# A change to a kernel

A Trainium2 kernel in raw Bass. Each change is traced through the code before it is run; then its result is given, and at the end why.

## The inputs

The reference program's inputs, by name, type and shape:

~~~text
x: float32 [16, 256, 256]
ctx_1024: float32 [16, 256, 256]
L0_xattn_igate_kernel: float32 [768, 8]
L0_xattn_igate_bias: float32 [8]
L0_xattn_fgate_kernel: float32 [768, 8]
L0_xattn_fgate_bias: float32 [8]
L0_xattn_outnorm_weight: float32 [8, 32]
L0_ffn_w12: float32 [8, 1024, 256]
L0_ffn_w3: float32 [8, 256, 512]
L0_ffn_gate_w: float32 [8, 256]
~~~

## The kernel

This version passes the check below. Parts that the changes do not touch are left out, as marked.

~~~python
from contextlib import ExitStack
import numpy as np
import concourse.bass as bass
from concourse import mybir
ALU = mybir.AluOpType
ACT = mybir.ActivationFunctionType
AX = mybir.AxisListType
F32 = mybir.dt.float32
F32R = mybir.dt.float32r
BF16 = mybir.dt.bfloat16
F16 = mybir.dt.float16
I32 = mybir.dt.int32
U32 = mybir.dt.uint32
P = 128
B, S, E = 16, 256, 256
NH, DH = 8, 32
NE, HID = 8, 512
TOPK = 2
NC = S // P
# ... lines 20 to 22 left out
DV = DH + 1
WIDE = 3
# ... lines 25 to 35 stand in the diff
NX = 4
KS = float(DH) ** -0.5
# ... lines 38 to 44 left out
LEAD = 4
# ... lines 46 to 49 left out
def wait(eng, sem, value):
    if isinstance(value, int) and value <= 0:
        return
    eng.wait_ge(sem, value)
class Steps:
    def __init__(self, eng, sem, base):
        self.eng, self.sem, self.base, self.n = eng, sem, base, 0
    def then(self, ins):
        ins.then_inc(self.sem, 1)
        self.n += 1
        self.eng.wait_ge(self.sem, self.base + self.n)
def build(nc, x, ctx, ctxv, ctxT, gkq, gkk, gkv, ibias, fbias, onw, w12T, w3T, gateT, ident, lgc, rmc, trib, iota, pairsT, listT, slots0, floors, out):
# ... lines 62 to 64 left out
    table = nc.dram_tensor("token_table", (ROWS, ROW), F32).ap()
# ... lines 66 to 73 left out
    with ExitStack() as stack:
# ... lines 75 to 80 left out
        bank = [weighs[:, 0, :], weighs[:, 1, :], dots[:, 0, :], dots[:, 1, :]]
# ... lines 82 to 85 left out
        tri = sb("tri", [P, 2, P], BF16)
# ... lines 87 to 91 left out
        index = sb("index", [P, TILES], U32)
# ... lines 93 to 95 left out
        onwb = sb("onwb", [P, NH, DH])
        X = [sb(f"x3_{i}", [P, NC, NH, DH]) for i in range(2)]
        TOT = [sb(f"tot{i}", [P, NC * NH, DV]) for i in range(2)]
        X2N = [sb(f"x2n{i}", [P, NC, E]) for i in range(2)]
        X2T = sb("x2t", [P, NC * NK, P])
        wabs, wden, least, mu, var, z, lnz, sc = (
# ... lines 102 to 107 left out
        SQ = sb("sq", [P, NC * NH, DH])
# ... lines 109 to 143 left out
        a.close()
        r = ExitStack()
# ... lines 146 to 169 stand in the diff
        def pad(name, w):
            sb(name, [P, w], on=f)
# ... lines 172 to 200 left out
        abs_ready, log_ready, g_ready, dcol_ready, cols_psum, cols_ready, fm_ready = sems(
# ... lines 202 to 207 left out
        in3, inv3, inx, x_out, row_out = two("in3"), two("inv3"), two("inx"), two("x_out"), two("row_out")
# ... lines 209 to 212 left out
        o0_taken, o1_taken, post_steps, cen_ready, sq_ready = sems(
            "o0_taken", "o1_taken", "post_steps", "cen_ready", "sq_ready")
        z_ready, z_log, nb_ready, sc_ready, mix_steps, x2_ready = sems(
            "z_ready", "z_log", "nb_ready", "sc_ready", "mix_steps", "x2_ready")
        late_steps, var3_log, rstd3, x2n_ready = sems("late_steps", "var3_log", "rstd3", "x2n_ready")
        x2t_psum, x2t_ready, score_psum, score_ready = sems(
            "x2t_psum", "x2t_ready", "score_psum", "score_ready")
        route_consts, slots_in, r_steps, r_diff, r_exp, r_ones, r_ranks, rank_taken = sems(
            "route_consts", "slots_in", "r_steps", "r_diff", "r_exp", "r_ones", "r_ranks", "rank_taken")
        slots_ready, pairs_ready, placed, row_ready, list_in, list_psum, tables, may_add = sems(
            "slots_ready", "pairs_ready", "placed", "row_ready", "list_in", "list_psum", "tables", "may_add")
        y_added, w3_in = two("y_added"), two("w3_in")
        xg_in = [sem(f"xg_in_{i}") for i in range(NX)]
        xt_psum, xh_ready, xl_ready, up_ready, sg_ready, hd_ready = sems(
            "xt_psum", "xh_ready", "xl_ready", "up_ready", "sg_ready", "hd_ready")
# ... lines 228 to 234 stand in the diff
            with eng.Fori(UNROLLED // NX, TILES // NX) as it:
                for x in range(NX):
                    step(it * NX + x, x)
            for x in range(NX):
                step(TILES // NX * NX + x, x)
        def has(b, back):
            return 0 <= b - back < B
# ... lines 242 to 256 left out
        def group(g):
            lo, hi = GROUPS[g]
            return NC * lo, NC * (hi - lo), TOPK * NC * lo
        def three_parts(eng, ops, src, rows_, counter, base_, lo, hi):
            for q in range(lo, hi):
                from_ = src[rows_, :] if q == 0 else rest[rows_, 0, q - 1, :]
# ... lines 263 to 270 left out
        def _(sp):
# ... lines 272 to 375 left out
            def load_w3(j, i):
                wait(sp, w3l_ready, j - 1)
                e = sp.value_load(etab[0:1, bass.ds(j, 1)], min_val=0, max_val=NE - 1)
                sp.dma_start(W3[i][:], w3T[:, bass.ds(e * (KH * E), KH * E)]).then_inc(w3_in[i], 16)
            def order(j, o):
                at = sp.value_load(clear[0:1, bass.ds(j, 1)], min_val=16, max_val=16 * TILES)
                sp.wait_ge(y_added[1 - o], at)
                sp.sem_inc(may_add, 1)
# ... lines 384 to 386 left out
            sp.wait_ge(tables, 1)
            load_w3(0, 0)
# ... lines 389 to 395 stand in the diff
                    sp.sem_inc(may_add, 1)
                elif j < 3:
                    sp.wait_ge(y_added[1 - j % 2], 16)
# ... lines 399 to 404 stand in the diff
                    order(it * 2 + o, o)
            for j in range((TILES - 2) // 2 * 2, TILES):
# ... lines 407 to 409 left out
            for i in range(2):
                sp.wait_ge(x_out[i], 16 * (B // 2))
                sp.wait_ge(row_out[i], 16 * (B // 2))
        @block.scalar
        def _(act):
# ... lines 415 to 485 left out
            def near(b):
                act.wait_ge(pv_group, NC * b + 1)
                wait(act, x2_ready, b - 1)
                nc.scalar.copy(TOT[b % 2][:, 0:NH, :].rearrange("p h d -> p (h d)"),
                               bank[4][:, 0:NH * DV]).then_inc(o0_taken, 1)
            def state(b, i):
                act.wait_ge(kv_psum, b + 1)
                wait(act, inter_ready, b - 1)
                for j in range(HG):
                    lo, hi = j * DH, (j + 1) * DH
                    kv = bank[6][lo:hi, 0:NG * HG * DV].rearrange("p (n j d) -> p n j d", n=NG, j=HG)
                    nc.scalar.mul(KVB[i][lo:hi, :, j, :], kv[:, :, j, :], KS).then_inc(kvb_ready, 1)
            def turned(b):
# ... lines 499 to 507 stand in the diff
            def head_scales(b):
                act.wait_ge(z_ready, b + 1)
# ... lines 510 to 512 left out
                nc.scalar.activation(sc[:], lnz[:], ACT.Exp, scale=-0.5).then_inc(sc_ready, 1)
            def normal_rows(b):
# ... lines 515 to 520 stand in the diff
                ins.then_inc(x2n_ready, 1)
            def store_rows(b):
                i = b % 2
                act.wait_ge(x2n_ready, b + 1)
                act.dma_start(out_t[b], X[i][:].rearrange("p c h d -> p c (h d)")).then_inc(x_out[i], 16)
                act.dma_start(table_t[b], X2N[i][:]).then_inc(row_out[i], 16)
# ... lines 527 to 547 left out
            def odds(g):
                nt = group(g)[1]
                act.wait_ge(r_diff, g + 1)
                nc.scalar.activation(ex[:, 0:nt], diff[:, 0:nt], ACT.Exp).then_inc(r_exp, 1)
            weights(0, 0)
            for b in range(B):
# ... lines 554 to 557 left out
                if has(b, 3):
                    turned(b - 3)
                weights(b, 1)
# ... lines 561 to 586 stand in the diff
                if b == B - 1:
# ... lines 588 to 590 left out
            def expert(j, x):
# ... lines 592 to 608 left out
                    nc.scalar.copy(W3H[i][:], W3[i][:]).then_inc(w3h_ready, 1)
# ... lines 610 to 618 stand in the diff
                    row_scales(B - 2)
# ... lines 620 to 630 left out
                if j == 7:
                    turned(B - 1)
                if j == 9:
                    odds(len(GROUPS) - 1)
            near(B - 1)
            piece_high(B - 1, last_hi)
            act.wait_ge(xt_psum, 1)
            nc.scalar.copy(XH[0][:].rearrange("p k s -> p (k s)"), bank[4][:, 0:E]).then_inc(xh_ready, 1)
            expert_tiles(act, expert)
        @block.vector
        def _(dve):
# ... lines 642 to 648 left out
            v.tensor_tensor(gc[:], gk[:], gv[:], ALU.add).then_inc(gc_ready, 1)
# ... lines 650 to 669 left out
            def preactivation(part):
                rows_ = (AHEAD, REST)[part]
                st = Steps(dve, pair_dve, 1 + K2 * part)
# ... lines 673 to 684 left out
            def maxima(part):
                rows_ = (AHEAD, REST)[part]
                st = Steps(dve, pair_dve, 1 + K2 * part)
# ... lines 688 to 692 left out
            def columns(part, from_):
                lo, hi = ((0, LEAD * NH), (LEAD * NH, B * NH))[part]
# ... lines 695 to 712 left out
            routing = Steps(dve, r_steps, 0)
            J, DUMMY, E32 = listc[:, 0:1], listc[:, 1:2], listc[:, 2:2 + NE]
            def te(t, nt):
                return t[:, 0:nt * NE].rearrange("p (t e) -> p t e", e=NE)
            def experts(nt):
                return io[:].unsqueeze(1).broadcast_to([P, nt, NE])
            def largest(g, k):
                c0, nt, _ = group(g)
                src = te(s2, nt) if k else scores[:, c0:c0 + nt, :]
                best = (m1, m2)[k]
                onehot = te(oh[:, k * nt * NE:(k + 1) * nt * NE], nt)
                def over_e(t):
                    return t[:, 0:nt].unsqueeze(2).broadcast_to([P, nt, NE])
                if k == 0:
# ... lines 727 to 735 stand in the diff
                c0, nt, _ = group(g)
                W = nt * NE
                v.tensor_tensor(diff[:, 0:nt], m2[:, 0:nt], m1[:, 0:nt], ALU.subtract).then_inc(r_diff, 1)
                routing.then(v.tensor_tensor(abf[:, 0:W], oh[:, 0:W], oh[:, W:2 * W], ALU.add))
                routing.then(v.tensor_reduce(fresh[:], te(abf, nt).rearrange("p t e -> p e t"), AX.X, ALU.add))
                if g:
# ... lines 742 to 755 stand in the diff
                routing.then(v.tensor_reduce(slotf[:, 0:TOPK * nt],
                                             prod[:, 0:2 * W].rearrange("p (t e) -> p t e", e=NE), AX.X, ALU.add))
                v.tensor_copy(slot[:, k0:k0 + TOPK * nt], slotf[:, 0:TOPK * nt]).then_inc(slots_ready, 1)
            def chances(g):
                _, nt, k0 = group(g)
                dve.wait_ge(r_exp, g + 1)
                if g == 0:
                    dve.wait_ge(route_consts, 48)
                routing.then(v.tensor_scalar(den2[:, 0:nt], ex[:, 0:nt], 1.0, None, ALU.add))
# ... lines 765 to 789 stand in the diff
                routing.then(v.tensor_reduce(rowf[:], sel[:], AX.X, ALU.add))
# ... lines 791 to 802 stand in the diff
                routing.then(v.tensor_copy(crow[0:1, 0:m], from_[0:1, 2 * w:2 * w + m]))
                routing.then(v.tensor_scalar(etab[0:1, lo:hi], crow[0:1, 0:m], float(NE - 1), None, ALU.min))
                routing.then(v.tensor_tensor(turns[0:1, 1:m], crow[0:1, 1:m], crow[0:1, 0:m - 1], ALU.not_equal))
                v.scalar_tensor_tensor(clear[0:1, lo:hi], turns[0:1, 0:m], 16.0, floor16[0:1, lo:hi],
                                       ALU.mult, ALU.add).then_inc(tables, 1)
            K3 = 5
            def heads(t):
                return t[:].unsqueeze(2).broadcast_to([P, NC * NH, DH])
# ... lines 811 to 818 left out
            def far(b):
                tot_ = TOT[b % 2]
                st = Steps(dve, post_steps, K3 * b)
# ... lines 822 to 830 left out
            def centre(b):
                tot_ = TOT[b % 2]
                vals = tot_[:, :, 0:DH]
                st = Steps(dve, post_steps, K3 * b + 1)
                dve.wait_ge(o1_taken, b + 1)
# ... lines 836 to 843 left out
                dve.sem_inc(cen_ready, 1)
                st.then(v.scalar_tensor_tensor(least[:], wden[:], HEAD_EPS, wden[:], ALU.mult, ALU.mult))
# ... lines 846 to 855 stand in the diff
                v.scalar_tensor_tensor(nb3[:], mv3[:, :, 0], -1.0, rs3[:], ALU.mult, ALU.mult).then_inc(nb_ready, 1)
            def take_scores(b, from_):
                dve.wait_ge(score_psum, b + 1)
                v.tensor_copy(scores[:, b * NC:(b + 1) * NC, :], from_.rearrange("p (c e) -> p c e", c=NC)
                              ).then_inc(score_ready, 1)
            def free_low(s):
                n = 2 * s + 1
                dve.wait_ge(free_hi, 2 * s + 2)
                v.tensor_tensor(flat_l[:, (W1 + n) * HID:(W1 + n + 1) * HID], room(flat_l, W1 + n, HID),
                                room(flat_h, W1 + n, HID), ALU.subtract).then_inc(free_lo, 1)
            def last_low(b):
# ... lines 867 to 872 stand in the diff
                i = b % 2
                if has(b, 1):
                    far(b - 1)
# ... lines 876 to 897 stand in the diff
                if b == 0:
# ... lines 899 to 907 stand in the diff
                    take_scores(b - 3, SCORES)
# ... lines 909 to 914 stand in the diff
                dve.wait_ge(xh_ready, j + 1)
                wait(dve, up_ready, 2 * (j - 1))
                v.tensor_tensor(XL[i][:].rearrange("p k s -> p (k s)"), bank[4][:, 0:E],
                                XH[i][:].bitcast(F32).rearrange("p k s -> p (k s)"),
                                ALU.subtract).then_inc(xl_ready, 1)
            def expert(j, i):
# ... lines 921 to 932 left out
                if up:
# ... lines 934 to 936 left out
                    v.tensor_tensor(HD[i][:], SG[i][:], bank[2 * i + 1][:], ALU.mult).then_inc(hd_ready, 1)
                if ahead:
                    low(j + 1, o)
                if down:
                    dve.wait_ge(y_psum, j)
                    wait(dve, y_added[o], 8 * (j - 1 - o))
                    v.tensor_scalar(YS[o][:], bank[6][:, 0:E], prob[:, j - 1:j], None, ALU.mult).then_inc(ys_ready, 1)
                if up:
                    dve.wait_ge(w3h_ready, j + 1)
                    wait(dve, y_psum, j - 1)
                    v.tensor_tensor(W3L[i][:], W3[i][:], W3H[i][:].bitcast(F32),
                                    ALU.subtract).then_inc(w3l_ready, 1)
                remains(j)
# ... lines 950 to 987 stand in the diff
        def _(pool):
            q = nc.gpsimd
            def low(piece, src, count):
                pool.wait_ge(w_hi, count)
                at = bass.ds(piece * HID, HID)
                q.tensor_tensor(flat_l[:, at], src, flat_h[:, at].bitcast(F32), ALU.subtract).then_inc(w_lo, 1)
            def load_w(piece, i, count):
                wait(pool, w_lo, count)
                pool.sem_inc(pool_carrier, 1)
                q.dma_start(wst[i][:], w12T[:, bass.ds(piece * HID, HID)]).then_inc(wst_in[i], 16)
            def gate_rests(part):
                rows_ = (AHEAD, REST)[part]
                pool.wait_ge(g_there, part + 1)
                pool.sem_inc(g_rest, 1)
# ... lines 1002 to 1030 left out
            def weighted(b, i):
                pool.wait_ge(inv3[i], loaded(b, i, LOADSV))
                wait(pool, kv_psum, b - 1)
                q.tensor_tensor(VW[i][:], AUG[i][:, 0],
                                cols[:, 0, bass.ds(b * NH, NH)].unsqueeze(2).broadcast_to([P, NH, DV]),
                                ALU.mult).then_inc(vw_ready, 1)
            def mix(b):
                i = b % 2
                parts_ = [TOT[i][:, c * NH:(c + 1) * NH, 0:DH] for c in range(NC)]
                pool.wait_ge(sc_ready, b + 1)
                for c in range(NC):
                    q.tensor_tensor(parts_[c], parts_[c], sc[:, c * NH:(c + 1) * NH].unsqueeze(2)
                                    .broadcast_to([P, NH, DH]), ALU.mult).then_inc(mix_steps, 1)
                for c in range(NC):
                    pool.wait_ge(mix_steps, 2 * NC * b + c + 1)
                    if c == NC - 1:
                        pool.sem_inc(y_done, 1)
                    q.tensor_tensor(parts_[c], parts_[c], onwb[:], ALU.mult).then_inc(mix_steps, 1)
                pool.wait_ge(inx[i], 8 * (b - i) + 16)
                for c in range(NC):
                    pool.wait_ge(mix_steps, 2 * NC * b + NC + c + 1)
                    ins = q.tensor_tensor(X[i][:, c], X[i][:, c], parts_[c], ALU.add)
                ins.then_inc(x2_ready, 1)
            def place(g, lo, hi):
                k0 = group(g)[2]
                pool.wait_ge(slots_ready, g + 1)
                pool.wait_ge(pairs_ready, g + 1)
                for k in range(k0 + lo, k0 + hi):
# ... lines 1059 to 1067 stand in the diff
            weighted(0, 0)
            for b in range(B):
                if b == B - 1:
# ... lines 1071 to 1076 stand in the diff
                                accum_op=ALU.add).then_inc(added[1 - b % 2], 16)
                if FREE_AT < b <= FREE_AT + FREE_STEPS:
                    n = 2 * (b - 1 - FREE_AT)
                    pool.wait_ge(free_minus, b - FREE_AT)
                    q.dma_start(flat_l[:, (W1 + n) * HID:(W1 + n + 1) * HID], minus2[:],
# ... lines 1082 to 1143 stand in the diff
        def _(pe):
            mm = nc.tensor.matmul
# ... lines 1146 to 1206 left out
            def values(b, i, c):
# ... lines 1208 to 1213 left out
                for h in range(NH):
# ... lines 1215 to 1217 left out
                    from_ = (hg * 2 + j % 2) * P
# ... lines 1219 to 1221 left out
            def turn_rows(b):
                pe.wait_ge(x2n_ready, b + 1)
                pe.wait_ge(o1_taken, min(b + 3, B))
                wait(pe, x2t_ready, b)
                for n in range(NC * NK):
                    ins = nc.tensor.transpose(bank[7][:, n * P:(n + 1) * P],
                                              X2N[b % 2][:, n // NK, n % NK * P:(n % NK + 1) * P], id_f[:])
                ins.then_inc(x2t_psum, 1)
            def route(b, to, at):
                pe.wait_ge(x2t_ready, b + 1)
                wait(pe, score_ready, b)
# ... lines 1233 to 1237 left out
            def ranks(g, to):
                _, nt, _ = group(g)
                W = nt * NE
                pe.wait_ge(r_ones, g + 1)
                mm(to[:, 0:W], tri[:, 0, :], abf[:, 0:W], start=True, stop=False)
                if g:
                    mm(to[:, 0:W].rearrange("p (t e) -> p t e", e=NE), tri[:, 1, :],
# ... lines 1245 to 1253 stand in the diff
                    nc.tensor.transpose(to[:, c * w:(c + 1) * w], listed[0:w, :, c], id_f[0:w, 0:w])
                nc.tensor.transpose(to[0:1, 2 * w:3 * w], cnt[0:w, 0:1], id_f[0:w, 0:w]).then_inc(list_psum, 1)
# ... lines 1256 to 1258 left out
            for b in range(B):
# ... lines 1260 to 1262 left out
                wait(pe, score_ready, b - 3)
                wait(pe, kvb_ready, HG * b)
                for n in range(NG):
# ... lines 1266 to 1272 stand in the diff
                if has(b, 3):
                    turn_rows(b - 3)
                if b == 2:
                    pe.wait_ge(o1_taken, 2)
                    columns(1, bank[7])
                exponents(b, i, 1)
                values(b, i, 0)
# ... lines 1280 to 1285 stand in the diff
                wait(pe, x2t_ready, b - 2)
                wait(pe, o1_taken, b)
                for n in range(NG):
                    ins = mm(bank[7][:, n * HG * DV:(n + 1) * HG * DV], kept(flat_h, b)[:, n, P:S],
# ... lines 1290 to 1296 stand in the diff
                if b + 1 < B:
                    exponents(b + 1, o, 0)
                values(b, i, 1)
            def rows(j, x):
                pe.wait_ge(xg_in[x], (16 // NX) * (j - x) + 16)
# ... lines 1302 to 1305 left out
            def expert(j, x):
                i, o = x % 2, 1 - x % 2
                up, ahead, down = stages(j)
                def half_up(half):
                    acc = bank[2 * i + half][:]
                    for k in range(NK):
                        wh = w12h[:, bass.ds(e, 1), k, half * HID:(half + 1) * HID].rearrange("p a h -> p (a h)")
                        wl = w12l[:, bass.ds(e, 1), k, half * HID:(half + 1) * HID].rearrange("p a h -> p (a h)")
                        mm(acc, XH[i][:, k, :], wl, start=(k == 0), stop=False)
# ... lines 1315 to 1321 stand in the diff
                    pe.wait_ge(xl_ready, j + 1)
                    wait(pe, hd_ready, j - 1)
# ... lines 1324 to 1334 left out
                if ahead:
                    rows(j + 1, (x + 1) % NX)
                if down:
# ... lines 1338 to 1343 stand in the diff
                        mm(acc, HTH[o][:, k, :], W3H[o][:, k * E:(k + 1) * E], start=False, stop=False)
                    pe.wait_ge(htl_ready, j)
                    for k in range(KH):
                        ins = mm(acc, HTL[o][:, k, :], W3H[o][:, k * E:(k + 1) * E], start=False, stop=(k == KH - 1))
                    ins.then_inc(y_psum, 1)
# ... lines 1349 to 1360 stand in the diff
                    turn_rows(B - 2)
                if j == 5:
                    route(B - 2, bank[7], 0)
                if j == 7:
                    pe.wait_ge(score_ready, B - 1)
                    turn_rows(B - 1)
                if j == 8:
# ... lines 1368 to 1377 stand in the diff
            rows(0, 0)
            pe.wait_ge(w_lo, W1)
            for i in range(2):
                pe.wait_ge(added[i], ADDED[i])
# ... lines 1382 to 1387 stand in the diff
           L0_xattn_fgate_bias, L0_xattn_outnorm_weight, L0_ffn_w12, L0_ffn_w3, L0_ffn_gate_w):
# ... lines 1389 to 1444 left out
~~~

## The check

Each version is built for the chip and then run in the instruction-level simulator with its race detector on. The run must end, and the outputs must be finite and agree with the reference within bounds. A version can fail by a data race, a semaphore race, a deadlock, NaN or inf, wrong values, a read of memory that it has not written, or a refusal by the build. The simulator fills memory that was never written with NaN and refuses most reads of bytes that still belong to an earlier tile.

## Change 1, to the kernel above

~~~diff
--- before.py
+++ after.py
@@ -25,11 +25,13 @@
 N = B * S
 NT = N // P
 TILES = (N * TOPK + NE * (P - 1)) // P
-CUT = B // 2
-FIRST = (CUT * S * TOPK - NE * (P - 1) + P - 1) // P
-GROUPS = ((0, 3), (3, 6), (6, CUT), (CUT, 12), (12, B))
-MOST = NC * 4 * NE
-LISTS = ((0, FIRST, 32), (FIRST, TILES, 64))
+GROUPS = ((0, 3), (3, 7), (7, 12), (12, B))
+MOST = NC * 5 * NE
+CUTS = (7, 12, B)
+FULL = [-(-(c * S * TOPK - NE * (P - 1)) // P) for c in CUTS[:2]]
+LISTS = ((0, FULL[0]), (FULL[0], FULL[1]), (FULL[1], TILES))
+LANES = 32
+TOTALS = 96
 ROWS = N + 2 * P
 ROW = E
 KH = HID // P
@@ -146,24 +148,25 @@
         minus2 = sb("minus2", [P, HID], on=r)
         def rt(name, w, dt=F32):
             return sb(name, [P, w], dt, on=r)
-        m1, m2, first, diff, ex, den2 = (rt(n, NC * 4) for n in ("m1", "m2", "first", "diff", "ex", "den2"))
-        ta, tb, s2 = (rt(n, MOST) for n in ("ta", "tb", "s2"))
+        m1, m2, first, diff, ex, den2 = (rt(n, NC * 5) for n in ("m1", "m2", "first", "diff", "ex", "den2"))
+        ta, s2 = (rt(n, MOST) for n in ("ta", "s2"))
         oh, prod = rt("oh", TOPK * MOST), rt("prod", TOPK * MOST)
         abf = rt("abf", MOST, BF16)
         fresh = rt("fresh", NE)
         seen = [rt(f"seen{i}", NE, BF16) for i in range(2)]
-        slotf = rt("slotf", TOPK * NC * 4)
+        slotf = rt("slotf", TOPK * NC * 5)
         slot = rt("slot", TOPK * NT, U32)
         pairs = sb("pairs", [P, TOPK * NT, 2], on=r)
         listed = sb("listed", [P, P, 2], on=r)
         listc = rt("listc", NE + 2)
         nei, neb = rt("nei", NE, I32), rt("neb", NE, I32)
         nef, done, toff, still = (rt(n, NE) for n in ("nef", "done", "toff", "still"))
+        now = rt("now", NE)
         base, offs, dlt, sel, ge = rt("base", NE + 1), rt("offs", NE + 2), rt("dlt", NE + 1), rt("sel", NE + 1), rt("ge", NE)
         rowf, cnt = rt("rowf", 1), rt("cnt", 1)
-        rowid = rt("rowid", 2, U32)
+        rowid = rt("rowid", len(LISTS), U32)
         zer = rt("zer", NE)
-        crow, turns, floor16 = rt("crow", TILES), rt("turns", TILES), rt("floor16", TILES)
+        crow, turns, floor16 = rt("crow", LANES), rt("turns", LANES), rt("floor16", TILES)
         r.close()
         early.close()
         f = ExitStack()
@@ -228,7 +231,7 @@
         ht_psum, hth_ready, htl_ready, y_psum, ys_ready = sems(
             "ht_psum", "hth_ready", "htl_ready", "y_psum", "ys_ready")
         w3h_ready, w3l_ready = sems("w3h_ready", "w3l_ready")
-        UNROLLED = 28
+        UNROLLED = 36
         def expert_tiles(eng, step):
             for j in range(UNROLLED):
                 step(j, j % NX)
@@ -389,7 +392,7 @@
             load_w3(1, 1)
             load_rows(B - 1, 1)
             for j in range(UNROLLED):
-                if j + 2 == FIRST:
+                if j + 2 == FULL[0]:
                     sp.wait_ge(tables, 2)
                 load_w3(j + 2, j % 2)
                 if j == 0:
@@ -399,6 +402,7 @@
                     sp.sem_inc(may_add, 1)
                 else:
                     order(j, j % 2)
+            sp.wait_ge(tables, 3)
             with sp.Fori(UNROLLED // 2, (TILES - 2) // 2) as it:
                 for o in range(2):
                     load_w3(it * 2 + o + 2, o)
@@ -499,9 +503,10 @@
                 act.wait_ge(x2t_psum, b + 1)
                 wait(act, score_psum, b)
                 nc.scalar.copy(X2T[:].rearrange("p k s -> p (k s)"), bank[7][:]).then_inc(x2t_ready, 1)
-            def squares(b, to):
+            def squares(b):
                 act.wait_ge(cen_ready, b + 1)
-                nc.scalar.activation(to, TOT[b % 2][:, :, 0:DH], ACT.Square).then_inc(sq_ready, 1)
+                wait(act, z_ready, b)
+                nc.scalar.activation(SQ[:], TOT[b % 2][:, :, 0:DH], ACT.Square).then_inc(sq_ready, 1)
             def row_scales(b):
                 act.wait_ge(late_steps, 2 * NC * (b + 1))
                 power(rs3[:], lnv3[:], mv3[:, :, 1], 0, var3_log, b + 1, rstd3)
@@ -515,6 +520,7 @@
                 i = b % 2
                 act.wait_ge(nb_ready, b + 1)
                 wait(act, row_out[i], 8 * (b - i))
+                wait(act, x2t_psum, b - 1)
                 for c in range(NC):
                     ins = nc.scalar.activation(X2N[i][:, c, :], X[i][:, c].rearrange("p h d -> p (h d)"),
                                                ACT.Identity, bias=nb3[:, c:c + 1], scale=rs3[:, c:c + 1])
@@ -561,26 +567,23 @@
                 if b == 0:
                     forget(1)
                 if has(b, 1):
-                    wait(act, row_out[1 - i], 8 * (b - 2 + i))
-                    wait(act, x2t_psum, b - 2)
-                    squares(b - 1, X2N[1 - i][:].rearrange("p c (h d) -> p (c h) d", h=NH))
-                if has(b, 2):
-                    row_scales(b - 2)
-                for gr, (lo, hi) in enumerate(GROUPS[:-1]):
-                    if b == hi + 3:
-                        odds(gr)
+                    squares(b - 1)
                 if b + 1 < B:
                     weights(b + 1, 0)
                 if has(b, 1):
                     head_scales(b - 1)
                 if has(b, 2):
-                    normal_rows(b - 2)
+                    row_scales(b - 2)
+                for gr, (lo, hi) in enumerate(GROUPS[:-1]):
+                    if b == hi + 4:
+                        odds(gr)
                 if b == 1:
                     gate_parts(1, 0, 2)
                     decays(1)
                     gate_parts(1, 2, 3)
                 if has(b, 2):
                     piece_high(b - 2, piece_hi if b - 2 < B - SOLO else last_hi)
+                    normal_rows(b - 2)
                     store_rows(b - 2)
                     if b - 2 < B - SOLO:
                         piece_minus(b - 2)
@@ -610,9 +613,10 @@
                 if isinstance(j, int):
                     remains(j)
             def remains(j):
+                if j == 0:
+                    turned(B - 3)
                 if j == 1:
-                    turned(B - 3)
-                    squares(B - 1, SQ[:])
+                    squares(B - 1)
                 if j in (2, 5, 9):
                     nc.scalar.preload_act_table_set("natural_log_exp_and_others")
                 if j == 2:
@@ -727,9 +731,9 @@
                     dve.wait_ge(score_ready, GROUPS[g][1])
                 routing.then(v.tensor_reduce(best[:, 0:nt], src, AX.X, ALU.max))
                 routing.then(v.tensor_tensor(te(ta, nt), src, over_e(best), ALU.is_equal))
-                routing.then(v.scalar_tensor_tensor(te(tb, nt), te(ta, nt), float(-NE), experts(nt), ALU.mult, ALU.add))
-                routing.then(v.tensor_reduce(first[:, 0:nt], te(tb, nt), AX.X, ALU.min))
-                routing.then(v.tensor_tensor(onehot, te(tb, nt), over_e(first), ALU.is_equal))
+                routing.then(v.scalar_tensor_tensor(te(ta, nt), te(ta, nt), float(-NE), experts(nt), ALU.mult, ALU.add))
+                routing.then(v.tensor_reduce(first[:, 0:nt], te(ta, nt), AX.X, ALU.min))
+                routing.then(v.tensor_tensor(onehot, te(ta, nt), over_e(first), ALU.is_equal))
                 if k == 0:
                     routing.then(v.scalar_tensor_tensor(te(s2, nt), onehot, -3.0e38, src, ALU.mult, ALU.add))
             def chosen(g):
@@ -742,14 +746,19 @@
                     v.tensor_tensor(seen[g % 2][:], fresh[:], seen[1 - g % 2][:], ALU.add).then_inc(r_ones, 1)
                 else:
                     v.tensor_copy(seen[0][:], fresh[:]).then_inc(r_ones, 1)
-            def slots(g, from_):
+            def take_ranks(g, from_):
                 _, nt, k0 = group(g)
                 W = nt * NE
                 dve.wait_ge(r_ranks, g + 1)
+                if g:
+                    more = float(P - 1) if g == len(GROUPS) - 1 else 0.0
+                    routing.then(v.tensor_scalar(nei[:], from_[:, TOTALS:TOTALS + NE], more, None, ALU.add))
                 routing.then(v.scalar_tensor_tensor(te(ta, nt), experts(nt), float(N),
                                                     from_[:, 0:W].rearrange("p (t e) -> p t e", e=NE), ALU.mult, ALU.add))
-                if g not in (2, len(GROUPS) - 1):
-                    dve.sem_inc(rank_taken, 1)
+                dve.sem_inc(rank_taken, 1)
+            def slots(g):
+                _, nt, k0 = group(g)
+                W = nt * NE
                 routing.then(v.tensor_tensor(prod[:, 0:2 * W].rearrange("p (k w) -> p k w", k=TOPK),
                                              oh[:, 0:2 * W].rearrange("p (k w) -> p k w", k=TOPK),
                                              ta[:, 0:W].unsqueeze(1).broadcast_to([P, TOPK, W]), ALU.mult))
@@ -765,25 +774,20 @@
                 routing.then(v.reciprocal(pairs[:, k0:k0 + nt, 1], den2[:, 0:nt]))
                 v.tensor_tensor(pairs[:, k0 + nt:k0 + 2 * nt, 1], ex[:, 0:nt], pairs[:, k0:k0 + nt, 1],
                                 ALU.mult).then_inc(pairs_ready, 1)
-            def counts(ph, totals):
+            def counts(ph):
                 if ph == 0:
                     routing.then(v.memset(zer[:], 0.0))
+                    routing.then(v.memset(done[:], 0.0))
                     routing.then(v.memset(base[:, 0:1], 0.0))
                     routing.then(v.memset(offs[:, 0:1], 0.0))
                     routing.then(v.memset(turns[:], 1.0))
                     routing.then(v.tensor_copy(offs[:, NE + 1:NE + 2], DUMMY))
-                    routing.then(v.tensor_copy(nei[:], totals))
-                else:
-                    routing.then(v.tensor_scalar(nei[:], totals, float(P - 1), None, ALU.add))
-                dve.sem_inc(rank_taken, 1)
                 routing.then(v.tensor_scalar(neb[:], nei[:], 7, None, ALU.arith_shift_right))
                 routing.then(v.tensor_copy(nef[:], neb[:]))
-                if ph:
-                    routing.then(v.tensor_tensor(still[:], nef[:], done[:], ALU.subtract))
-                    routing.then(v.tensor_tensor(toff[:], E32, done[:], ALU.add))
-                n_, start = (still, toff[:]) if ph else (nef, E32)
-                routing.then(v.tensor_tensor_scan(base[:, 1:], n_[:], zer[:], 0.0, ALU.add, ALU.add))
-                routing.then(v.tensor_tensor(offs[:, 1:NE + 1], start, base[:, 0:NE], ALU.subtract))
+                routing.then(v.tensor_tensor(still[:], nef[:], done[:], ALU.subtract))
+                routing.then(v.tensor_tensor(toff[:], E32, done[:], ALU.add))
+                routing.then(v.tensor_tensor_scan(base[:, 1:], still[:], zer[:], 0.0, ALU.add, ALU.add))
+                routing.then(v.tensor_tensor(offs[:, 1:NE + 1], toff[:], base[:, 0:NE], ALU.subtract))
                 routing.then(v.tensor_tensor(dlt[:], offs[:, 1:], offs[:, 0:NE + 1], ALU.subtract))
             def list_rows(ph):
                 routing.then(v.scalar_tensor_tensor(sel[:], base[:], J, dlt[:], ALU.is_le, ALU.mult))
@@ -791,12 +795,14 @@
                 v.tensor_tensor(rowid[:, ph:ph + 1], rowf[:], J, ALU.add).then_inc(row_ready, 1)
                 routing.then(v.tensor_scalar(ge[:], base[:, 1:], J, None, ALU.is_le))
                 v.tensor_reduce(cnt[:], ge[:], AX.X, ALU.add).then_inc(row_ready, 1)
-                if ph == 0:
-                    routing.then(v.tensor_scalar(done[:], base[:, 0:NE], -1.0, float(FIRST), ALU.mult, ALU.add))
-                    routing.then(v.scalar_tensor_tensor(done[:], done[:], 0.0, nef[:], ALU.max, ALU.min))
+                if ph < len(LISTS) - 1:
+                    lo, hi = LISTS[ph]
+                    routing.then(v.tensor_scalar(now[:], base[:, 0:NE], -1.0, float(hi - lo), ALU.mult, ALU.add))
+                    routing.then(v.scalar_tensor_tensor(now[:], now[:], 0.0, still[:], ALU.max, ALU.min))
+                    routing.then(v.tensor_tensor(done[:], done[:], now[:], ALU.add))
             def take_list(ph, from_):
-                lo, hi, w = LISTS[ph]
-                m = hi - lo
+                lo, hi = LISTS[ph]
+                m, w = hi - lo, LANES
                 dve.wait_ge(list_psum, ph + 1)
                 routing.then(v.tensor_copy(index[:, lo:hi], from_[:, 0:m]))
                 routing.then(v.tensor_copy(prob[:, lo:hi], from_[:, w:w + m]))
@@ -846,10 +852,10 @@
             def row_statistics(b):
                 dve.wait_ge(x2_ready, b + 1)
                 statistics(late_steps, b, X[b % 2][:].rearrange("p c h d -> p c (h d)"), st3, mv3)
-            def variances(b, from_):
+            def variances(b):
                 st = Steps(dve, post_steps, K3 * b + 4)
                 dve.wait_ge(sq_ready, b + 1)
-                st.then(v.tensor_reduce(var[:], from_, AX.X, ALU.add))
+                st.then(v.tensor_reduce(var[:], SQ[:], AX.X, ALU.add))
                 v.scalar_tensor_tensor(z[:], var[:], 1.0 / DH, least[:], ALU.mult, ALU.add).then_inc(z_ready, 1)
             def row_means(b):
                 dve.wait_ge(rstd3, b + 1)
@@ -867,6 +873,16 @@
                 dve.wait_ge(last_hi, b - (B - SOLO) + 1)
                 v.tensor_tensor(kept(flat_l, b).bitcast(F32R), kept(flat_l, b), kept(flat_h, b),
                                 ALU.subtract).then_inc(last_lo, 1)
+            def mix(b):
+                tot_ = TOT[b % 2][:, :, 0:DH]
+                dve.wait_ge(sc_ready, b + 1)
+                routing.then(v.tensor_tensor(tot_, tot_, heads(sc), ALU.mult))
+                routing.then(v.tensor_tensor(tot_.rearrange("p (c h) d -> p c h d", c=NC),
+                                             tot_.rearrange("p (c h) d -> p c h d", c=NC),
+                                             onwb[:].unsqueeze(1).broadcast_to([P, NC, NH, DH]), ALU.mult))
+                dve.wait_ge(inx[b % 2], 16 * (B // 2))
+                rows_ = X[b % 2][:].rearrange("p c h d -> p (c h) d")
+                v.tensor_tensor(rows_, rows_, tot_, ALU.add).then_inc(x2_ready, 1)
             RANKS = bank[6][:, 384:512]
             SCORES = bank[6][:, NH * DV:NH * DV + NC * NE]
             for b in range(B):
@@ -876,22 +892,11 @@
                 combine(b, 0)
                 if b == 2:
                     columns(1, bank[7])
-                for gr, (lo, hi) in enumerate(GROUPS[:-1]):
-                    if b == hi + 3:
-                        largest(gr, 1)
-                        chosen(gr)
                 if has(b, 1):
                     centre(b - 1)
-                for gr, (lo, hi) in enumerate(GROUPS[:3]):
+                for gr, (lo, hi) in enumerate(GROUPS[:-1]):
                     if b == hi + 4:
-                        slots(gr, RANKS)
-                        chances(gr)
-                        if gr == 2:
-                            counts(0, RANKS[:, 64:64 + NE])
-                if b == GROUPS[2][1] + 5:
-                    list_rows(0)
-                if has(b, 2):
-                    row_statistics(b - 2)
+                        take_ranks(gr, RANKS)
                 combine(b, 1)
                 if b == B - 1:
                     take_list(0, RANKS)
@@ -899,9 +904,9 @@
                     preactivation(1)
                     maxima(1)
                 if has(b, 1):
-                    variances(b - 1, X2N[1 - i][:].rearrange("p c (h d) -> p (c h) d", h=NH))
+                    variances(b - 1)
                 if has(b, 2):
-                    row_means(b - 2)
+                    row_statistics(b - 2)
                 if b == 1:
                     three_parts(dve, v, negM, REST, m_parts, 2 * PARTS - 1, 0, PARTS)
                 if has(b, 3) and b < B - 1:
@@ -909,6 +914,20 @@
                 for gr, (lo, hi) in enumerate(GROUPS[:-1]):
                     if b == hi + 2:
                         largest(gr, 0)
+                    if b == hi + 3:
+                        largest(gr, 1)
+                        chosen(gr)
+                    if b == hi + 4 and b < B - 1:
+                        slots(gr)
+                if has(b, 2):
+                    row_means(b - 2)
+                for gr in range(2):
+                    if b == GROUPS[gr][1] + 4:
+                        chances(gr)
+                if b == GROUPS[1][1] + 5:
+                    counts(0)
+                if b == GROUPS[1][1] + 6:
+                    list_rows(0)
                 if FREE_AT < b <= FREE_AT + FREE_STEPS:
                     free_low(b - FREE_AT - 1)
             def low(j, i):
@@ -950,38 +969,48 @@
             FINAL = bank[7][:, 384:512]
             def remains(j):
                 if j == 0:
-                    slots(3, FINAL)
+                    slots(2)
+                    chances(2)
                     centre(B - 1)
                 if j == 1:
-                    chances(3)
+                    take_scores(B - 3, bank[7][:, 0:NC * NE])
                     row_statistics(B - 2)
                 if j == 2:
-                    take_scores(B - 3, bank[7][:, 0:NC * NE])
-                    variances(B - 1, SQ[:])
+                    variances(B - 1)
+                    counts(1)
+                if j == 3:
+                    mix(B - 1)
+                if j == 4:
+                    row_statistics(B - 1)
                 if j == 5:
                     take_scores(B - 2, bank[7][:, 0:NC * NE])
-                    row_statistics(B - 1)
+                    list_rows(1)
                 if j == 8:
                     take_scores(B - 1, bank[7][:, 0:NC * NE])
-                    largest(4, 0)
+                    largest(3, 0)
                 if j == 9:
-                    largest(4, 1)
-                    chosen(4)
+                    largest(3, 1)
+                    chosen(3)
                 if j == 10:
-                    slots(4, FINAL)
-                    chances(4)
+                    take_ranks(3, FINAL)
+                    slots(3)
                 if j == 11:
-                    counts(1, FINAL[:, 64:64 + NE])
-                if j == 12:
-                    list_rows(1)
+                    chances(3)
+                if j == 16:
+                    take_list(1, bank[7])
+                if j == 20:
+                    counts(2)
                 if j == 21:
-                    take_list(1, bank[7])
+                    list_rows(2)
+                if j == 33:
+                    take_list(2, bank[7])
             last_low(B - 3)
             last_low(B - 2)
             take_scores(B - 4, SCORES)
             last_low(B - 1)
+            low(0, 0)
             far(B - 1)
-            low(0, 0)
+            take_ranks(2, RANKS)
             for j in range(TILES + 1):
                 expert(j, j % 2)
         @block.gpsimd
@@ -1059,9 +1088,9 @@
                     q.indirect_dma_start(out=places, out_offset=bass.IndirectOffsetOnAxis(ap=slot[:, k:k + 1], axis=0),
                                          in_=pairs[:, k, :], in_offset=None).then_inc(placed, 16)
             def fetch_list(ph):
-                w = LISTS[ph][2]
+                w = LANES
                 pool.wait_ge(row_ready, 2 * ph + 2)
-                pool.wait_ge(placed, 16 * TOPK * NT // 2 * (ph + 1))
+                pool.wait_ge(placed, 16 * TOPK * NC * CUTS[ph])
                 q.indirect_dma_start(out=listed[0:w].rearrange("p s c -> p (s c)"), out_offset=None, in_=place_rows,
                                      in_offset=bass.IndirectOffsetOnAxis(ap=rowid[0:w, ph:ph + 1], axis=0)
                                      ).then_inc(list_in, 16)
@@ -1071,6 +1100,10 @@
                     fetch_list(0)
                 if has(b, 2):
                     mix(b - 2)
+                if has(b + 1, 0):
+                    if b == LEAD - 1:
+                        pool.wait_ge(cols_ready, 2)
+                    weighted(b + 1, 1 - b % 2)
                 if has(b, 3):
                     pool.wait_ge(minus_ready, b - 2)
                     q.dma_start(flat_l[:, (b - 3 + KEPT) * HID:(b - 2 + KEPT) * HID], minus[1 - b % 2][:],
@@ -1082,62 +1115,67 @@
                                 accum_op=ALU.add).then_inc(free_added, 16)
                 if b == 1:
                     gate_rests(1)
-                if b == LEAD - 1:
-                    pool.wait_ge(cols_ready, 2)
-                if has(b + 1, 0):
-                    weighted(b + 1, 1 - b % 2)
                 if b == 8:
                     pool.wait_ge(slots_in, 16)
                 if b in (8, 9, 10):
                     place(0, 4 * (b - 8), 4 * (b - 7))
-                if b in (11, 12):
-                    place(1, 6 * (b - 11), 6 * (b - 10))
-                if b == 13:
-                    place(2, 0, 5)
+                if b == 11:
+                    place(1, 0, 2)
+                if b in (12, 13):
+                    place(1, 5 * b - 58, 5 * b - 53)
                 if b == 14:
-                    place(2, 5, 8)
+                    place(1, 12, 16)
+            def seen_rows(j):
+                for cut, (lo, hi) in zip(CUTS[:2], LISTS):
+                    if j < hi:
+                        return cut * S
+                return ROWS
             def gather(j):
                 x = j % NX
                 wait(pool, xt_psum, j - NX + 1)
                 q.indirect_dma_start(out=XG[x][:], out_offset=None,
-                                     in_=table[0:CUT * S, :] if j < FIRST else table,
+                                     in_=table[0:seen_rows(j), :],
                                      in_offset=bass.IndirectOffsetOnAxis(ap=index[:, j:j + 1], axis=0)
                                      ).then_inc(xg_in[x], 16)
             def add(j):
                 o = j % 2
                 pool.wait_ge(ys_ready, j + 1)
                 pool.wait_ge(may_add, j + 1)
-                q.indirect_dma_start(out=out[0:CUT * S, :] if j < FIRST else out, out_offset=bass.IndirectOffsetOnAxis(ap=index[:, j:j + 1], axis=0),
+                q.indirect_dma_start(out=out[0:seen_rows(j), :], out_offset=bass.IndirectOffsetOnAxis(ap=index[:, j:j + 1], axis=0),
                                      in_=YS[o][:], in_offset=None, compute_op=ALU.add).then_inc(y_added[o], 16)
             pool.wait_ge(tables, 1)
-            for i in range(2):
-                pool.wait_ge(x_out[i], 8 * CUT)
-                pool.wait_ge(row_out[i], 8 * CUT)
             pool.wait_ge(zero_out, 64)
             pool.wait_ge(s_ready, 2 * NG * (B - 1))
+            for i in range(2):
+                pool.wait_ge(x_out[i], 16 * (CUTS[1] // 2))
+                pool.wait_ge(row_out[i], 16 * (CUTS[1] // 2))
             for j in range(NX - 1):
                 gather(j)
             mix(B - 2)
             for j in range(TILES + 1):
-                if j + NX - 1 == FIRST:
+                if j + NX - 1 == FULL[0]:
                     pool.wait_ge(tables, 2)
+                if j + NX - 1 == FULL[1]:
+                    pool.wait_ge(tables, 3)
                     for i in range(2):
                         pool.wait_ge(x_out[i], 16 * (B // 2))
                         pool.wait_ge(row_out[i], 16 * (B // 2))
                 if j + NX - 1 < TILES:
                     gather(j + NX - 1)
-                if j == 3:
-                    mix(B - 1)
                 if j >= 1:
                     add(j - 1)
-                if j in (1, 2):
-                    place(3, 2 * (j - 1), 2 * j)
-                if 4 <= j < 10:
-                    place(3, 2 * (j - 2), 2 * (j - 1))
-                if 11 <= j < 19:
-                    place(4, 2 * (j - 11), 2 * (j - 10))
-                if j == 19:
+                if j == 0:
+                    place(2, 0, 4)
+                if 1 <= j < 4:
+                    place(2, 2 * j + 2, 2 * j + 4)
+                if 4 <= j < 14:
+                    place(2, j + 6, j + 7)
+                if j == 14:
                     fetch_list(1)
+                if 15 <= j < 31:
+                    place(3, j - 15, j - 14)
+                if j == 31:
+                    fetch_list(2)
             for o in range(2):
                 pool.wait_ge(y_added[o], 16 * ((TILES + 1 - o) // 2))
         @block.tensor
@@ -1245,9 +1283,9 @@
                        seen[1 - g % 2][:].unsqueeze(1).broadcast_to([P, nt, NE]), start=False, stop=False)
                 for s in range(1, nt):
                     mm(to[:, s * NE:W], tri[:, 1, :], abf[:, 0:W - s * NE], start=False, stop=(s == nt - 1))
-                mm(to[:, 64:64 + NE], tri[:, 1, :], seen[g % 2][:], start=True, stop=True).then_inc(r_ranks, 1)
+                mm(to[:, TOTALS:TOTALS + NE], tri[:, 1, :], seen[g % 2][:], start=True, stop=True).then_inc(r_ranks, 1)
             def turn_list(ph, to):
-                w = LISTS[ph][2]
+                w = LANES
                 pe.wait_ge(list_in, 16 * (ph + 1))
                 pe.wait_ge(row_ready, 2 * ph + 2)
                 for c in range(2):
@@ -1266,7 +1304,7 @@
                     ins = mm(bank[6][:, n * HG * DV:(n + 1) * HG * DV], KN[i][:, n * P:(n + 1) * P],
                              VW[i][:, n * HG:(n + 1) * HG, :], start=True, stop=True)
                 ins.then_inc(kv_psum, 1)
-                for gr, (lo, hi) in enumerate(GROUPS[:3]):
+                for gr, (lo, hi) in enumerate(GROUPS[:-1]):
                     if b == hi + 4:
                         pe.wait_ge(kvb_ready, HG * (b + 1))
                         ranks(gr, bank[6][:, 384:512])
@@ -1280,6 +1318,7 @@
                 scores_(b, i, 1)
                 pe.wait_ge(kvb_ready, HG * (b + 1))
                 if b == B - 1:
+                    pe.wait_ge(rank_taken, 2)
                     turn_list(0, bank[6][:, 384:512])
                 if b == 2:
                     pe.wait_ge(cols_ready, 2)
@@ -1290,7 +1329,7 @@
                              KVB[i][:, n].rearrange("p j d -> p (j d)"), start=True, stop=True)
                 ins.then_inc(inter_ready, 1)
                 if has(b, 3) and b < B - 1:
-                    for gr, (lo, hi) in enumerate(GROUPS[:3]):
+                    for gr, (lo, hi) in enumerate(GROUPS[:-1]):
                         if b >= hi + 4:
                             wait(pe, rank_taken, gr + 1)
                     route(b - 3, bank[6], NH * DV)
@@ -1315,7 +1354,7 @@
                         mm(acc, XL[i][:, k, :], wh, start=False, stop=False)
                         ins = mm(acc, XH[i][:, k, :], wh, start=False, stop=(k == NK - 1))
                     ins.then_inc(up_ready, 1)
-                if isinstance(j, int) and j == FIRST:
+                if isinstance(j, int) and j == FULL[0]:
                     pe.wait_ge(tables, 2)
                 if up:
                     e = pe.value_load(etab[0:1, bass.ds(j, 1)], min_val=0, max_val=NE - 1)
@@ -1338,6 +1377,8 @@
                     acc = bank[6][:, 0:E]
                     pe.wait_ge(hth_ready, j)
                     pe.wait_ge(w3l_ready, j)
+                    if isinstance(j, int) and j == 1:
+                        pe.wait_ge(rank_taken, 3)
                     wait(pe, ys_ready, j - 1)
                     for k in range(KH):
                         mm(acc, HTH[o][:, k, :], W3L[o][:, k * E:(k + 1) * E], start=(k == 0), stop=False)
@@ -1349,12 +1390,8 @@
             FINAL = bank[7][:, 384:512]
             def remains(j):
                 if j == 0:
-                    pe.wait_ge(o1_taken, B)
-                    ranks(3, FINAL)
+                    turn_rows(B - 3)
                 if j == 1:
-                    pe.wait_ge(rank_taken, 4)
-                    turn_rows(B - 3)
-                if j == 2:
                     route(B - 3, bank[7], 0)
                 if j == 4:
                     pe.wait_ge(score_ready, B - 2)
@@ -1368,10 +1405,15 @@
                     route(B - 1, bank[7], 0)
                 if j == 10:
                     pe.wait_ge(score_ready, B)
-                    ranks(4, FINAL)
-                if j == 21:
-                    pe.wait_ge(rank_taken, 5)
+                    ranks(3, FINAL)
+                if j == 16:
+                    pe.wait_ge(rank_taken, 4)
                     turn_list(1, bank[7])
+                if j == 33:
+                    pe.wait_ge(tables, 2)
+                    turn_list(2, bank[7])
+                if j == UNROLLED - 1:
+                    pe.wait_ge(tables, 3)
             pe.wait_ge(tables, 1)
             route(B - 4, bank[6], NH * DV)
             pe.wait_ge(o0_taken, B)
@@ -1382,6 +1424,8 @@
             pe.wait_ge(free_added, 16 * FREE_STEPS)
             pe.wait_ge(free_lo, FREE_STEPS)
             pe.wait_ge(last_lo, SOLO)
+            pe.wait_ge(score_ready, B - 3)
+            ranks(2, bank[6][:, 384:512])
             expert_tiles(pe, expert)
 _OUT = (ROWS, E)
 def kernel(x, ctx_1024, L0_xattn_igate_kernel, L0_xattn_igate_bias, L0_xattn_fgate_kernel,
~~~

### Trace

**Step 1, the hunks in order.**
- Constants: four groups, `CUTS`, `FULL`, three `LISTS`, `LANES = 32`, `TOTALS = 96`.
- SBUF: `tb` goes, `now` comes; `MOST`, `crow`, `turns` and `rowid` are resized.
- `UNROLLED` goes 28 to 36. SP waits on `tables` 2 and 3.
- Scalar: `squares` always writes `SQ`; `normal_rows` gains a wait on `x2t_psum`; `row_scales`, `odds` and `normal_rows` move; `odds` fires at `hi + 4`. In `remains`, `turned(B-3)` moves to j=0.
- Vector: `tb` folds into `ta`; `slots` splits into `take_ranks` and `slots`; `counts` becomes uniform; `list_rows` accumulates `done`; `variances` reads `SQ`; a new `mix`; new loop and `remains` schedules.
- Pool: the `placed` threshold, `weighted` moved, `place` and `fetch_list` rescheduled, gather and add windows.
- Tensor: totals at column 96, `rank_taken` waits, `ranks(2)` before the experts, a new `remains`.

**Step 2, constants.** N=4096 and TILES = 9208//128 = 71. `MOST` = 2·5·8 = 80. FULL = ceil(2568/128) = 21 and ceil(5128/128) = 41. The list lengths are 21, 20 and 30, all within 32 lanes. `UNROLLED` 36 divides by 4: the dynamic steps run 36..67, then 68..71, which is TILES+1 steps. SP's Fori runs it=18..33 and loads 38..69, after `sp.wait_ge(tables, 3)`. The counts agree.

**Step 3, SBUF.** `oh` and `prod` grow by 128 B each, while three 256 B buffers become two of 320 B. The whole growth is a few hundred bytes. The total cannot be formed from the printed lines.

**Step 4, PSUM ranks.** Does the widest group meet the totals? Groups 1 and 2 have W=64 and W=80, and the totals sit at 96..103 of the 128-column window. The totals matmul's `start=True` clears bits, not data, over the bank, as the Trainium skill's PSUM page states, and the rank chain has ended by then. For `ranks(2)` in bank 6, `pe.wait_ge(score_ready, B - 3)` covers the last score read. At j=1 `pe.wait_ge(rank_taken, 3)` precedes the write of `acc`. No overlap is found.

**Step 5, `ta`, `oh`, `nei` on Vector.** `take_ranks(0)` and `slots(0)` run at b=7, and group 1's pair at b=11. `largest` runs at b=5, 9 and 14 (k=0) and at 6, 10 and 15 (k=1), so nothing writes `ta` in between. `nei` from g=1 (b=11) is consumed by `counts(0)` at b=12. The value from g=2, taken after the loop, is consumed by `counts(1)` at j=2; the one from g=3 (j=10) by `counts(2)` at j=20. The in-place `te(ta)` operations each wait through `routing.then`. These hold.

**Step 6, placing.** Group 1 has 16 columns: 0-2 at b=11, 2-7 and 7-12 at b=12 and 13, 12-16 at b=14. `placed` ≥ 16·4·7 = 448 is 28 scatters, which is 12+16. Group 2 has 20 columns: j=0 takes 4, j=1..3 takes 6, j=4..13 takes 10. Group 3 takes 16 at j=15..30. The thresholds 768 and 1024 match 48 and 64 scatters.

**Step 7, list buffers.** `fetch_list(1)` overwrites `listed` after Pool has waited `tables` 1, and `fetch_list(2)` after `tables` 2 at j=18. `tables` follows `list_psum`, so the transposes have finished reading.

**Step 8, X2N and SQ in the loop.** `normal_rows(b)` overwrites the buffer `turn_rows(b-2)` reads; x2t_psum ≥ b-1 says that turn is done. `squares(b)` overwrites `SQ` after z_ready ≥ b, which follows `variances(b-1)`. Both are ordered.

**Step 9, who runs `odds` for each group?** Vector's `chances(g)` opens with `dve.wait_ge(r_exp, g + 1)`, and the printed incrementer of `r_exp` is `odds(g)`. On Scalar the loop is `for gr, (lo, hi) in enumerate(GROUPS[:-1])` with `if b == hi + 4: odds(gr)`.
- gr=0: hi=3, b=7, runs.
- gr=1: hi=7, b=11, runs.
- gr=2: hi=12, b=16. `range(B)` ends at 15, so it never runs.

In `remains`, j=9 calls `odds(len(GROUPS) - 1)`, which is `odds(3)`. No printed line calls `odds(2)`.

**Step 10, can a left-out line supply it?** Lines 588-590 under `if b == B - 1:` and 620-630 in `remains` are left out and unchanged. Before the change, `hi + 3` over hi = 3, 6, 8, 12 gave b = 6, 9, 11, 15, so all of groups 0..3 were covered, and j=9 did group 4. Every group had exactly one `odds`. An extra call in an unchanged line would have incremented `r_exp` a sixth time in the passing version, with no purpose there. The printed lines therefore leave group 2 without its exponential.

**Step 11, following the wait.** After the loop Vector runs `take_ranks(2, RANKS)`, then `expert(0)` and `remains(0)`: `slots(2)`, `chances(2)`, `centre(B - 1)`. `chances(2)` waits r_exp ≥ 3, while the value is 2. The next increment could only be `odds(3)` at Scalar's j=9. Scalar's `remains(1)` calls `squares(B - 1)`, which waits cen_ready ≥ 16. The sixteenth `cen_ready` comes from `centre(B - 1)`, which stands behind `chances(2)` on Vector. So Vector waits for Scalar's j=9 and Scalar waits at j=1 for Vector. Even past that, `odds(3)` waits r_diff ≥ 4, set by `chosen(3)` at Vector's j=9. The cycle is closed on every schedule.

**Step 12, does anything stop the run earlier?**
- In the loop, `chances(0)` at b=7 has `odds(0)` at Scalar's b=7 after `row_scales(5)`, whose statistics Vector issues before `chances`; b=11 is alike.
- `list_rows(0)` at b=13 precedes `fetch_list(0)` at b=15, and `take_list(0)` gives `tables` 1.
- `ranks(2)` needs r_ones ≥ 3, given by `chosen(2)` at b=15.
- Pool's move of `weighted` behind `mix(b-2)` adds only a wait on sc_ready ≥ b-1, set in Scalar's iteration b-1.
- Vector's new `mix(B-1)` at j=3 uses SBUF operands, legal for it, and is never reached.

No earlier race shows in the printed lines.

**Step 13, weighing.** The missing `odds(2)` is certain and independent of timing. The other changed places checked hold. The forecast is that the run stalls at `chances(2)` in Vector's first expert step, with Scalar stuck on `cen_ready`.

Verdict before the run: it deadlocks (chance of passing: 4 in 100).

### Result

The version deadlocked.

~~~text
DeadlockException: Deadlock detected!
simulate(): machine quiescent with 16 timeline(s) still parked — deadlock:
  Core 0: DVE waits for ACT, ACT waits for DVE.
  The program has branches, so an instruction said to be still to come may never run.
  Core 0: DVE is stuck at I-4253 (TensorScalarPtr, kernel.py:773): r_exp (Sem204) is 2 and must be >= 3. ACT I-2634 (Activation, kernel.py:557) would add 1, but comes 91 instructions after I-2498, where ACT is stuck.
  Core 0: ACT is stuck at I-2498 (EventSemaphore, just before kernel.py:509): cen_ready (Sem184) is 15 and must be >= 16. DVE I-4266 (EventSemaphore, just before kernel.py:851) would add 1, but comes 8 instructions after I-4253, where DVE is stuck.
  Core 0: PL is stuck at I-6014 
~~~

## Trying a fix

Steps 9 to 11 found this: `chances(2)` holds DVE at `r_exp` 2 of 3, and ACT stands at `cen_ready` 15 of 16. The third exponential must follow `chosen(2)` and precede ACT's `squares(B - 1)`; after the last `piece_high`, ACT has that place.

~~~diff
--- before.py
+++ after.py
@@ -639,4 +639,5 @@
             near(B - 1)
             piece_high(B - 1, last_hi)
+            odds(2)
             act.wait_ge(xt_psum, 1)
             nc.scalar.copy(XH[0][:].rearrange("p k s -> p (k s)"), bank[4][:, 0:E]).then_inc(xh_ready, 1)
~~~

`odds(2)` waits for `r_diff` 3, which Vector gives at b=15, before anything that needs Scalar's later work, so no new cycle appears. `ex` was last read by `chances(1)`, and group 3 writes `diff` only after `chances(2)`. The tile thresholds recount correctly. The main risk is hidden behind the stall: `row_statistics(B - 1)` now runs at j=4 and rewrites `mv3`, while the call of `row_means(B - 2)` is in a left-out line. Chance of passing: 72 in 100.

The patched version passed the check.

The run confirms that the single `odds(2)` breaks the cycle and that nothing behind the stall fails this check; the patched version was not run on a chip. The patch cures the fault: it supplies the missing exponentials and takes back nothing of the change. The forecast's worry over `mv3` rested on a left-out line and did not show. No run tested the other hunks one by one.

## Why change 1 failed

The rule comes from the code: `chances(g)` opens with `dve.wait_ge(r_exp, g + 1)`, so every group needs its own `odds(g)`, placed where Scalar can reach it without work that Vector does after `chances(g)`. Before the change, `hi + 3` kept the fourth group's call at b=15, the last iteration. A chip would hang too: the waits cannot be met, which the Trainium skill's page on debugging hangs names as a usual cause.

The trace in hindsight. The forecast was right. Step 9 decided it by running `hi + 4` for every group, and step 11 followed both sides of the cycle. Two side claims are false. Step 3 says that "the whole growth is a few hundred bytes", but it leaves out `crow` and `turns`, which shrink from 71 to 32 words and give back 312 B; the printed sizes together fall by 52 B for each partition. Step 12 says Pool's moved `weighted` "adds only a wait on sc_ready ≥ b-1"; in the original kernel `weighted` already stood behind `mix(b - 2)`, so the move adds no wait. It takes `weighted` ahead of the Pool waits on `minus_ready` and `free_minus`. Step 10 inferred what left-out lines lack; the message, which names an increment of `r_exp` beyond the stuck ACT wait, and the one-line repair settle that doubt. Step 3 left the space total open; the build succeeded. The patched version passed, so steps 4 to 8 hide no fault that the check reports.

To carry over. When a change alters group boundaries or the offset at which a loop handles a group, list the firing iteration for every group on every engine, and confirm that each is inside the loop or has a call after it, placed before any wait that depends on its consumer.
